# A change to a kernel

A Trainium2 kernel in raw Bass. Each change is traced through the code before it is run; then its result is given, and at the end why.

## The inputs

From the reference program:

~~~python
kernel_name = 'mk_adaln_d1_jaxref_r4_982c0a'
~~~

The reference program's inputs, by name, type and shape:

~~~text
L0_attn_hidden_states: float32 [4, 1024, 512]
L0_attn_Wq: float32 [2048, 512]
L0_attn_bq: float32 [2048]
L0_attn_Wk: float32 [512, 512]
L0_attn_bk: float32 [512]
L0_attn_Wv: float32 [512, 512]
L0_attn_bv: float32 [512]
L0_attn_Wo: float32 [512, 2048]
L0_ffn_Wg_s: float32 [512, 352]
L0_ffn_Wu_s: float32 [512, 352]
L0_ffn_Wd_s: float32 [352, 512]
L0_ffn_Wg: float32 [8, 512, 352]
L0_ffn_Wu: float32 [8, 512, 352]
L0_ffn_Wd: float32 [8, 352, 512]
L0_ffn_Wr: float32 [512, 8]
L0_ffn_br: float32 [8]
L0_ffn_rb: float32 [8]
L0_c: float32 [4, 512]
L0_wmod: float32 [512, 3072]
~~~

## The kernel

This version passes the check below. Parts that the changes do not touch are left out, as marked.

~~~python
from contextlib import ExitStack
import numpy as np
import concourse.bass as bass
from concourse import mybir
F32 = mybir.dt.float32
F32R = mybir.dt.float32r
I32 = mybir.dt.int32
U32 = mybir.dt.uint32
ALU = mybir.AluOpType
ACT = mybir.ActivationFunctionType
AX_X = mybir.AxisListType.X
P = 128
B, S, D = 4, 1024, 512
HEADS, KVH = 16, 4
GROUP = HEADS // KVH
KC = D // P
BLK = 512
TB = BLK // P
BB = S // BLK
TPB = S // P
TOK = B * S
TILES = TOK // P
EXPERTS, TOPK, FF = 8, 2, 352
# ... lines 24 to 29 left out
class Count:
    def __init__(self, sem, head):
        self.sem = sem
        self.head = head
    def start(self, eng):
        eng.sem_inc(self.sem, self.head)
    def wait(self, eng, n):
        eng.wait_ge(self.sem, n + self.head)
# ... lines 38 to 55 left out
def setup(nc, io, keep):
    with Stage(nc, "set") as ctx:
        sem = ctx.sem
# ... lines 59 to 111 left out
        def _(dve):
# ... lines 113 to 132 left out
            for n, v in enumerate((R_GA, R_GB)):
# ... lines 134 to 138 left out
                dve.scalar_tensor_tensor(rows[:, v], sgn[:, n], -1.0, mag[:, n], ALU.add, ALU.mult).then_inc(rows_done, 1)
        @block.tensor
        def _(pe):
            pe.wait_ge(sc_done, 1)
            pe.wait_ge(wmod_in[0], 16)
            for v in (SA, CA):
                for n in range(KC):
                    at = (v * KC + n) * B
                    for c in range(KC):
                        last = pe.matmul(psC[:, at:at + B], wmod[:, 0, c, v * D + n * P:v * D + (n + 1) * P],
# ... lines 149 to 156 left out
def keys_values(nc, io, keep):
    with Stage(nc, "kv") as ctx:
        sem, count = ctx.sem, ctx.count
# ... lines 160 to 167 left out
        st = sb("st", [P, TB, 6])
# ... lines 169 to 195 left out
        bn_done, ag_done, var_done = count("bn_done"), count("ag_done", 1), count("var_done")
# ... lines 197 to 217 left out
        def _(sp):
# ... lines 219 to 230 left out
            with sp.Fori(0, B - 1) as i:
# ... lines 232 to 240 left out
        def _(pool):
            wql_done.start(pool)
            for n in range(HEADS // QW):
# ... lines 244 to 252 left out
        def _(act):
# ... lines 254 to 302 left out
            with act.Fori(0, B - 1) as i:
# ... lines 304 to 306 left out
        def _(dve):
            def front_stats(g):
                dve.wait_ge(x_in, 16 * (g + 1))
                ag_done.wait(dve, TB * g)
                for j in range(TB):
                    dve.bn_stats(st[:, j], xt[:, j]).then_inc(bn_done.sem, 1)
                bn_done.wait(dve, TB * (g + 1))
                nmr_done.wait(dve, g)
                dve.memset(spare[:, :], 0.0)
                for j in range(TB):
                    dve.bn_aggr(mv[:, j], st[:, j]).then_inc(ag_done.sem, 1)
                ag_done.wait(dve, TB * (g + 1))
# ... lines 319 to 324 left out
            def front_split(g, b, q, chunks):
                for c in chunks:
                    tr_done.wait(dve, KC * g + c + 1)
                    lo_done.wait(dve, KC * g + c - 1)
                    dve.tensor_scalar(hf[:, c % 2], psT[c % 2][:, :], keep["modc"][:, b, CA, c:c + 1],
                                      keep["modc"][:, b, SA, c:c + 1], ALU.mult, ALU.add).then_inc(hf_done.sem, 1)
# ... lines 331 to 334 left out
            def tile(t, tt):
                k_mm.wait(dve, t + 1)
                er_done.wait(dve, t)
                dve.tensor_tensor(kb[:, :], psK[tt % 2][:, :], bkv[:, 0], ALU.add).then_inc(kb_done.sem, 1)
                v_mm.wait(dve, t + 1)
                v_lo.wait(dve, t)
                dve.tensor_tensor(vf[:, :], psV[:, :], bkv[:, 1], ALU.add).then_inc(vb_done.sem, 1)
                er_done.wait(dve, t + 1)
                k_lo.wait(dve, t)
                dve.tensor_tensor(kf[:, :], ek[:, :], rk[:, :], ALU.add).then_inc(k_done.sem, 1)
# ... lines 345 to 351 left out
            def sums(i):
# ... lines 353 to 358 left out
                for n in range(2):
                    pair = psKV[n][:, :].rearrange("p (h w d) -> p h w d", h=2, w=2)
                    last = dve.tensor_tensor(keep["kvT"][:, i, 2 * n * P:2 * (n + 1) * P].rearrange("p (h d) -> p h d", h=2),
                                             kvs[:, n], pair[:, :, 1], ALU.add)
# ... lines 363 to 370 left out
            for x in (hf_done, lo_done, kb_done, vb_done, k_done, k_lo, v_lo, sums_done, ag_done, nmr_done):
# ... lines 372 to 388 left out
            with dve.Fori(0, B - 1) as i:
# ... lines 390 to 392 left out
        def _(pe):
# ... lines 394 to 413 left out
            def sums(t, tt):
# ... lines 415 to 418 left out
                for h in range(KVH):
                    at = slice(h * P, (h + 1) * P)
                    ps = psKV[h // 2][:, 2 * P * (h % 2):2 * P * (h % 2 + 1)]
                    pe.matmul(ps, v[:, 0, at], k[:, :, at], start=(first and h % 2 == 0), stop=False,
                              skip_group_check=True)
                    pe.matmul(ps[:, P:2 * P], v[:, 1, at], k[:, 0, at], start=False, stop=end,
# ... lines 425 to 432 left out
                    last = pe.transpose(psS[:, h * P:(h + 1) * P], ksb[:, h * P:(h + 1) * P], keep["ident"][:, :])
                last.then_inc(ks_mm.sem, 1)
            for x in (tr_done, kv_mm, v_mm):
                x.start(pe)
            front_transpose(0, range(KC))
            def batch(i, last):
                for q in range(BB):
                    for j in range(TB):
                        tt = q * TB + j
                        t = TPB * i + tt
                        if j == 0:
                            lo_done.wait(pe, KC * (BB * i + q + 1))
                        tile(t, q, j)
                        if tt == 1:
                            sums_done.wait(pe, 5 * i)
                        if tt >= 1:
                            sums(t - 1, tt - 1)
                        ahead = not (last and q == BB - 1)
                        if ahead and j in (1, 2):
                            front_transpose(BB * i + q + 1, range(2 * (j - 1), 2 * j))
                sums(TPB * i + TPB - 1, TPB - 1)
                key_columns(i)
            with pe.Fori(0, B - 1) as i:
                batch(i, False)
            batch(B - 1, True)
def queries(nc, io, keep):
    with Stage(nc, "q") as ctx:
        sem, count = ctx.sem, ctx.count
        def sb(name, shape, dt=F32):
            return ctx.enter_context(nc.sbuf_tensor(name, shape, dt))
        def psum(name, shape):
            return ctx.enter_context(nc.psum_tensor(name, shape, F32))
        STEPS = HEADS * BB
        WR = 2
        hT = [sb(f"qhT{q}", [P, 2, KC, BLK], F32R) for q in range(BB)]
        bq = sb("bq", [P, HEADS])
        gate = sb("gate", [P, D])
        kvb = sb("kvb", [P, D])
        wo = [sb(f"wo{n}", [P, D]) for n in range(WR)]
        w2f = sb("w2f", [P, D])
        w2 = [sb(f"w2_{n}", [P, 2, D + 2], F32R) for n in range(2)]
        bqn = sb("bqn", [P, HEADS])
        uq = sb("uq", [P, BLK])
        eq = sb("eq", [P, 2, BLK])
        rq = sb("rq", [P, 2, BLK])
        qf = sb("qf", [P, 2, BLK])
        qr = sb("qr", [P, 2, 2, BLK], F32R)
        nrm = sb("nrm", [P, 2, TB])
        rn = sb("rn", [P, 2, TB])
        xin = sb("xin", [P, BB, TB, D])
        acc = sb("acc", [P, BB, TB, D])
        st = sb("st2", [P, TPB, 6])
        spare = sb("spare2", [P, 1])
        mvb = sb("mvb", [P, TPB, 2])
        mv = sb("mv2", [P, B, TPB, 2])
        sd = sb("sd2", [P, B, TPB])
        HD = D // 2
        psQ = psum("psQ", [P, BLK])
        psO1 = psum("psO1", [P, TB, HD])
        psO2 = psum("psO2", [P, TB, D])
        psW = psum("psW", [P, D])
        bq_in, gate_in = sem("bq_in"), sem("gate_in")
        wo_in = [sem(f"wo_in{n}") for n in range(WR)]
        hT_in = [sem(f"hT_in{q}") for q in range(BB)]
        xin_in = sem("xin_in")
        acc_out = [sem(f"acc_out{q}") for q in range(BB)]
        acc_stored = count("acc_stored", BB)
        bn_done, ag_done, mv_done = count("bn_done2"), count("ag_done2", 1), count("mv_done2", 1)
        var_done, sd_done, rstd_done, nmr_done = sem("var2_done"), sem("sd2_done"), sem("rstd2_done"), sem("nmr2_done")
        kvb_done = count("kvb_done")
        w2_mm = count("w2_mm", WR)
        w2f_done, w2_hi, w2_lo = count("w2f_done", 1), count("w2_hi"), count("w2_lo", 1)
        q_mm = count("q_mm", BB)
        bqn_done = sem("bqn_done")
        u_done, r_done = count("u_done"), count("r_done", 1)
        er_done, qf_done = count("eqrq_done", 3), count("qf_done", 3)
        q_hi, q_lo = count("q_hi"), count("q_lo", 2)
        nrm_done, rn_done = count("nrm_done"), count("rn_done", 2)
        o_mm = count("o_mm", 2 * TB + 1)
        acc_done = count("acc_done", TB * STEPS)
# ... lines 513 to 518 stand in the diff
                w2_mm.wait(sp, HEADS * i + h - WR + 1)
                sp.dma_start(wo[h % WR][:, :], io["woT"][:, h]).then_inc(wo_in[h % WR], 16)
            def load_h(i, q):
                q_mm.wait(sp, STEPS * i - (BB - 1) + q)
                sp.dma_start(hT[q][:, :, :, :].bitcast(F32), io["hTs"][BB * i + q]).then_inc(hT_in[q], 16)
            sp.dma_start(bq[:, :], io["bq"]).then_inc(bq_in, 16)
            with sp.Fori(0, B) as i:
                w2f_done.wait(sp, HEADS * i)
                sp.dma_start(gate[:, :], io["modrows"][R_GA, i].partition_broadcast(P)).then_inc(gate_in, 16)
                for h in range(WR):
                    load_wo(i, h)
                for q in range(BB):
                    load_h(i, q)
                acc_done.wait(sp, TB * STEPS * i - TB * (STEPS - BB))
                for q in range(BB):
                    sp.dma_start(xin[:, q], x_blocks[BB * i + q]).then_inc(xin_in, 16)
                for h in range(WR, HEADS):
                    load_wo(i, h)
        @block.scalar
        def _(act):
            def w2_split(i, h):
                w2f_done.wait(act, HEADS * i + h + 1)
                o_mm.wait(act, TB * (STEPS * i + BB * (h - 1)))
                act.activation(w2[h % 2][:, 0, 0:D], w2f[:, :], ACT.Copy).then_inc(w2_hi.sem, 1)
            def exps(i, s):
                n, h = STEPS * i + s, s // BB
                q_mm.wait(act, n + 1)
                er_done.wait(act, n)
                qf_done.wait(act, n - 1)
                act.activation(uq[:, :], psQ[:, :], ACT.Relu, bias=bqn[:, h:h + 1], scale=-1.0)\
                   .then_inc(u_done.sem, 1)
                act.activation(rq[:, s % 2], psQ[:, :], ACT.Relu, bias=bq[:, h:h + 1]).then_inc(r_done.sem, 1)
                u_done.wait(act, n + 1)
                act.activation(eq[:, s % 2], uq[:, :], ACT.Exp, scale=-1.0).then_inc(er_done.sem, 1)
            def upper(i, s):
                n = STEPS * i + s
                qf_done.wait(act, n + 1)
                o_mm.wait(act, TB * (n - 1))
                act.activation(qr[:, s % 2, 0], qf[:, s % 2], ACT.Copy).then_inc(q_hi.sem, 1)
            for x in (r_done, er_done):
                x.start(act)
# ... lines 560 to 577 stand in the diff
        def _(dve):
            def w2_gate(i, h):
                w2_mm.wait(dve, HEADS * i + h + 1)
                w2_lo.wait(dve, HEADS * i + h)
                dve.tensor_tensor(w2f[:, :], psW[:, :], gate[:, :], ALU.mult).then_inc(w2f_done.sem, 1)
            def w2_split(i, h):
                w2_hi.wait(dve, HEADS * i + h + 1)
                if h % GROUP < 2:
                    cols = slice(2 * (h // GROUP), 2 * (h // GROUP) + 2)
                    dve.tensor_scalar_mul(w2[h % 2][:, 0, D:D + 2], keep["ks_hi"][:, i, cols].bitcast(F32), 1.0)
                    dve.tensor_scalar_mul(w2[h % 2][:, 1, D:D + 2], keep["ks_lo"][:, i, cols].bitcast(F32), 1.0)
                dve.tensor_tensor(w2[h % 2][:, 1, 0:D], w2f[:, :], w2[h % 2][:, 0, 0:D].bitcast(F32),
                                  ALU.subtract).then_inc(w2_lo.sem, 1)
            def square(i, s):
                n = STEPS * i + s
                er_done.wait(dve, n + 1)
                q_lo.wait(dve, n - 1)
                dve.tensor_tensor(qf[:, s % 2], eq[:, s % 2], rq[:, s % 2], ALU.add)\
                   .then_inc(qf_done.sem, 1)
            def lower(i, s):
                n = STEPS * i + s
                q_hi.wait(dve, n + 1)
                dve.tensor_tensor(qr[:, s % 2, 1], qf[:, s % 2], qr[:, s % 2, 0].bitcast(F32),
                                  ALU.subtract).then_inc(q_lo.sem, 1)
            def norms(i, s):
                n = STEPS * i + s
                o_mm.wait(dve, TB * (n + 1))
                rn_done.wait(dve, n - 1)
                dve.tensor_scalar_add(nrm[:, s % 2], psO2[:, :, HD], NORM_EPS).then_inc(nrm_done.sem, 1)
                nrm_done.wait(dve, n + 1)
                acc_done.wait(dve, TB * (n - 1))
                dve.reciprocal(rn[:, s % 2], nrm[:, s % 2]).then_inc(rn_done.sem, 1)
            def add(i, s):
                n, q = STEPS * i + s, s % BB
                rn_done.wait(dve, n + 1)
                if s < BB:
                    acc_stored.wait(dve, BB * (i - 1) + q + 1)
                    dve.wait_ge(xin_in, 16 * BB * (i + 1))
                else:
                    acc_done.wait(dve, TB * (n - 1))
                base = xin if s < BB else acc
                for j in range(TB):
                    for half, ps in ((slice(0, HD), psO1[:, j]), (slice(HD, D), psO2[:, j, 0:HD])):
# ... lines 621 to 662 stand in the diff
            dve.wait_ge(sd_done, 1)
            dve.reciprocal(keep["rstd2"][:, :, :], sd[:, :, :]).then_inc(rstd_done, 1)
            dve.wait_ge(rstd_done, 1)
            dve.scalar_tensor_tensor(keep["nmr2"][:, :, :], mean, -1.0, keep["rstd2"][:, :, :], ALU.mult, ALU.mult)\
               .then_inc(nmr_done, 1)
        @block.tensor
        def _(pe):
            def query(i, s):
                n, h, q = STEPS * i + s, s // BB, s % BB
                if s < BB:
                    pe.wait_ge(hT_in[q], 16 * (i + 1))
                r_done.wait(pe, n)
                todo = [(w, a, c) for c in range(KC) for w, a in ((0, 0), (0, 1), (1, 0))]
                for m, (w, a, c) in enumerate(todo):
                    wt = keep["wq_lo" if w else "wq_hi"]
                    last = pe.matmul(psQ[:, :], wt[:, h, c], hT[q][:, a, c],
                                     start=(m == 0), stop=(m == len(todo) - 1))
                last.then_inc(q_mm.sem, 1)
            def weight(i, h):
                pe.wait_ge(wo_in[h % WR], 16 * (HEADS // WR * i + h // WR + 1))
                w2f_done.wait(pe, HEADS * i + h)
                g = h // GROUP
                pe.matmul(psW[:, :], kvb[:, g * P:(g + 1) * P], wo[h % WR][:, :], start=True, stop=True)\
                  .then_inc(w2_mm.sem, 1)
            def output(i, s):
                n, h = STEPS * i + s, s // BB
                q_lo.wait(pe, n + 1)
                w2_lo.wait(pe, HEADS * i + h + 1)
                for j in range(TB):
                    tok = slice(j * P, (j + 1) * P)
                    if j == 0:
                        acc_done.wait(pe, TB * (n - 1) + 2)
                    elif j == 1 or j == 3:
                        acc_done.wait(pe, TB * (n - 1) + j + 1)
                    elif j == 2:
                        acc_done.wait(pe, TB * n)
                    for half, ps in ((slice(0, HD), psO1[:, j]), (slice(HD, D + 2), psO2[:, j, 0:HD + 2])):
                        for m, (a, w) in enumerate(((0, 0), (0, 1), (1, 0))):
                            last = pe.matmul(ps, qr[:, s % 2, a, tok], w2[h % 2][:, w, half],
                                             start=(m == 0), stop=(m == 2))
# ... lines 703 to 719 stand in the diff
            with pool.Fori(0, B) as i:
                for q in range(BB):
                    acc_done.wait(pool, TB * (STEPS * i + STEPS - BB + q + 1))
                    pool.dma_start(x1_blocks[BB * i + q], acc[:, q]).then_inc(acc_out[q], 16)
                for q in range(BB):
                    pool.wait_ge(acc_out[q], 16 * (i + 1))
                    pool.sem_inc(acc_stored.sem, 1)
GU = 2 * FF
NF = len(FCH)
FPAD = NF * P
SLOTS = TOPK * TILES + EXPERTS
def shared_expert(nc, io, keep):
    with Stage(nc, "sh") as ctx:
        sem, count = ctx.sem, ctx.count
        def sb(name, shape, dt=F32):
            return ctx.enter_context(nc.sbuf_tensor(name, shape, dt))
        def psum(name, shape):
            return ctx.enter_context(nc.psum_tensor(name, shape, F32))
        AHEAD = 3
        XB = 4
        gu_raw = sb("gu_raw", [P, GU])
        gu = sb("gu", [P, 2, KC, GU], F32R)
        dn = sb("dn", [P, 2, NF, D], F32R)
        wr_raw = sb("wr_raw", [P, KC, EXPERTS])
        wr = sb("wr", [P, 2, KC, EXPERTS], F32R)
        rowsb = sb("rowsb", [P, 3, D])
        x1t = sb("x1t", [P, XB, D])
        h2t = sb("h2t", [P, 2, D])
        hTr = sb("hTr", [P, 2, 2, D], F32R)
        act_t = sb("act_t", [P, FPAD])
        aTr = sb("aTr", [P, 2, FPAD], F32R)
        yg = gu_raw[:, 0:D]
        psT = psum("psT_", [P, D])
        psL = psum("psL", [P, D])
        psG = psum("psG", [P, D])
        psU = psum("psU", [P, D])
        psA = psum("psA", [P, D])
        psY = [psum(f"psY{n}", [P, D]) for n in range(2)]
        gu_in = [sem(f"gu_in{c}") for c in range(KC)]
        dn_in = [sem(f"dn_in{c}") for c in range(NF)]
        wr_in = sem("wr_in")
        raw_hi, raw_lo, wr_hi, wr_lo = sem("raw_hi"), sem("raw_lo"), sem("wr_hi"), sem("wr_lo")
        pad_done = sem("pad_done")
        norm_rows_in, gate_in = sem("norm_rows_in"), sem("gate_in_")
        x_in = [sem(f"x1_in{n}") for n in range(XB)]
        h2_out = [sem(f"h2_out{n}") for n in range(2)]
        xs_out = [sem(f"xs_out{n}") for n in range(XB)]
        z_done, sc_done, h2_done = count("z2_done"), count("sc2_done", 1), count("h2_done", 1)
        t_mm, hi_done, lo_done = count("t_mm", 2), count("hi2_done"), count("lo2_done", 1)
        l_mm = count("l_mm")
        g_mm, u_mm = count("g_mm"), count("u_mm", 2)
        sil_done, a_done = count("sil_done", 1), count("a_done", 1)
        ta_mm, ahi_done, alo_done = count("ta_mm", 1), count("ahi_done"), count("alo_done", 1)
        y_mm = count("y_mm", 1)
        yg_done, xs_done = count("yg_done", 2), count("xs_done", 2)
        logits_done = sem("logits_done")
        x1_tiles = io["x1"].rearrange("(t p) d -> t p d", p=P)
        xs_tiles = io["xs"].rearrange("(t p) d -> t p d", p=P)
        h2_tiles = io["h2"].rearrange("(t p) d -> t p d", p=P)
        block = ctx.block()
        def slots(eng, step):
            with eng.Fori(0, B - 1) as i:
                for tt in range(TPB):
                    step(i, tt, False)
            for tt in range(TPB):
                step(B - 1, tt, True)
        def in_range(tt, ahead, last):
            return not last or tt + ahead < TPB
        @block.sync
        def _(sp):
            def load_x(i, tt):
                t = TPB * i + tt
                n = (tt + XB) % XB
                sp.wait_ge(xs_out[n], 16 * ((TPB // XB) * i + tt // XB + 1))
                sp.dma_start(x1t[:, n], x1_tiles[t]).then_inc(x_in[n], 16)
            def store_h2(i, tt):
                t = TPB * i + tt
                h2_done.wait(sp, t + 1)
                sp.dma_start(h2_tiles[t], h2t[:, tt % 2]).then_inc(h2_out[tt % 2], 16)
            def norm_rows(i):
# ... lines 800 to 844 left out
        def _(act):
# ... lines 846 to 852 left out
            def upper(i, tt):
                t = TPB * i + tt
                t_mm.wait(act, t + 1)
                u_mm.wait(act, t - 1)
                act.activation(hTr[:, tt % 2, 0], psT[:, :], ACT.Copy).then_inc(hi_done.sem, 1)
# ... lines 858 to 867 left out
            def step(i, tt, last):
                upper_a(i, tt)
                if in_range(tt, 2, last):
                    upper(*ahead(i, tt, 2))
# ... lines 872 to 887 left out
            upper(0, 0)
            norm(0, 2)
            upper(0, 1)
# ... lines 891 to 893 left out
        def _(dve):
            def modulate(i, tt):
# ... lines 896 to 901 left out
                dve.tensor_tensor(h2t[:, tt % 2], h2t[:, tt % 2], rowsb[:, 0], ALU.add).then_inc(h2_done.sem, 1)
            def lower(i, tt):
                hi_done.wait(dve, TPB * i + tt + 1)
                dve.tensor_tensor(hTr[:, tt % 2, 1], psT[:, :], hTr[:, tt % 2, 0].bitcast(F32), ALU.subtract)\
                   .then_inc(lo_done.sem, 1)
# ... lines 907 to 915 left out
            def add(i, tt):
                t = TPB * i + tt
                y_mm.wait(dve, t + 1)
                xs_done.wait(dve, t)
                if tt == 0:
                    dve.wait_ge(gate_in, 16 * (i + 1))
                dve.tensor_tensor(yg, psY[tt % 2][:, :], rowsb[:, 2], ALU.mult).then_inc(yg_done.sem, 1)
                yg_done.wait(dve, t + 1)
                dve.tensor_tensor(x1t[:, tt % XB], yg, x1t[:, tt % XB], ALU.add).then_inc(xs_done.sem, 1)
            def step(i, tt, last):
                lower_a(i, tt)
                if in_range(tt, 2, last):
                    lower(*ahead(i, tt, 2))
# ... lines 929 to 932 left out
                add(i, tt)
# ... lines 934 to 949 left out
            lower(0, 0)
            modulate(0, 2)
            lower(0, 1)
# ... lines 953 to 1025 left out
def route(nc, io, keep):
    with Stage(nc, "rt") as ctx:
        sem = ctx.sem
# ... lines 1029 to 1050 left out
        before = sb("before", big)
# ... lines 1052 to 1058 left out
        slot = sb("slot", [P, TOPK, TILES])
# ... lines 1060 to 1103 left out
        def _(dve):
            at = [0]
            def then(ins):
                at[0] += 1
                ins.then_inc(d, 1)
                dve.wait_ge(d, at[0])
# ... lines 1110 to 1120 left out
            then(dve.tensor_tensor(bias[:, :], bias2[:, 0], bias2[:, 1], ALU.add))
            dve.tensor_tensor(lg[:, :, :], keep["logits"][:, :, :], over_tiles(bias), ALU.add).then_inc(lg_done, 1)
# ... lines 1123 to 1125 left out
            for k in range(TOPK):
# ... lines 1127 to 1131 left out
                if k == 0:
                    then(dve.scalar_tensor_tensor(pr[:, :, :], oh[0][:, :, :], -2.0, pr[:, :, :], ALU.mult, ALU.add))
            dve.tensor_tensor(mask[:, :, :], oh[0][:, :, :], oh[1][:, :, :], ALU.add).then_inc(mask_done, 1)
            then(dve.tensor_tensor(den[:, :], top[:, 0], top[:, 1], ALU.add))
# ... lines 1136 to 1142 left out
            while step < TILES:
                a, b = scan[n], scan[1 - n]
                then(dve.tensor_tensor(b[:, step:], a[:, step:], a[:, :TILES - step], ALU.add))
# ... lines 1146 to 1154 left out
            while step < EXPERTS:
                a, b = ends[m], ends[1 - m]
                then(dve.tensor_tensor(b[:, step:], a[:, step:], a[:, :EXPERTS - step], ALU.add))
# ... lines 1158 to 1163 left out
            then(dve.tensor_tensor(place[:, :, :], before[:, :, :], over_tiles(base), ALU.add))
            then(dve.tensor_tensor(place[:, :, :], place[:, :, :],
                                   psB[:, 0:TE].rearrange("p (t e) -> p t e", e=EXPERTS), ALU.add))
            for k in range(TOPK):
                then(dve.tensor_tensor(prod[:, :, :], place[:, :, :], oh[k][:, :, :], ALU.mult))
                then(dve.reduce_sum(slot[:, k], prod[:, :, :], AX_X))
            then(dve.tensor_copy(keep["slot_i"][:, :], slot[:, :, :].rearrange("p k t -> p (k t)")))
# ... lines 1171 to 1181 left out
            with dve.Fori(0, PAIRS // RING) as i:
# ... lines 1183 to 1192 left out
        def _(pe):
# ... lines 1194 to 1207 left out
            with pe.Fori(1, PAIRS // RING) as i:
# ... lines 1209 to 1213 left out
def routed_experts(nc, io, keep):
    with Stage(nc, "re") as ctx:
        sem, count = ctx.sem, ctx.count
# ... lines 1217 to 1245 left out
        def slots(eng, step):
            with eng.Fori(0, SLOTS // U - 1) as i:
# ... lines 1248 to 1256 left out
        def _(sp):
            for n in range(U):
                sp.sem_inc(y_out[n], 16)
            with sp.Fori(0, SLOTS // U) as i:
# ... lines 1261 to 1266 left out
        def _(pool):
            idx_done.start(pool)
            with pool.Fori(0, SLOTS // U) as i:
# ... lines 1270 to 1382 left out
def combine(nc, io, keep):
    with Stage(nc, "cb") as ctx:
        sem, count = ctx.sem, ctx.count
# ... lines 1386 to 1407 left out
        def _(sp):
# ... lines 1409 to 1423 left out
            with sp.Fori(0, B - 1) as i:
# ... lines 1425 to 1429 left out
        def _(pool):
            with pool.Fori(0, TILES // U) as i:
# ... lines 1432 to 1444 left out
        def _(act):
            with act.Fori(0, B // 2) as i:
# ... lines 1447 to 1456 left out
        def _(dve):
            for x in (t2_done, t3_done, sum_done):
                x.start(dve)
            with dve.Fori(0, B // 2) as i:
                for q in range(2):
                    dve.wait_ge(gate_in[q], 16 * (i + 1))
                    for tt in range(TPB):
# ... lines 1464 to 1466 left out
                        dve.scalar_tensor_tensor(t2[:, tt % 2], yk[:, tt % U, 1], keep["w"][:, 1, bass.ds(t, 1)],
                                                 t1[:, tt % 2], ALU.mult, ALU.add).then_inc(t2_done.sem, 1)
# ... lines 1469 to 1473 left out
                        dve.tensor_tensor(xs[:, tt % U], t3[:, tt % 2], xs[:, tt % U], ALU.add).then_inc(sum_done.sem, 1)
def block_program(nc, io):
    with ExitStack() as ctx:
# ... lines 1477 to 1490 left out
        with ExitStack() as attn:
# ... lines 1492 to 1497 left out
            keep["wq_hi"] = ab("wq_hi", [P, HEADS, KC, P], F32R)
            keep["wq_lo"] = ab("wq_lo", [P, HEADS, KC, P], F32R)
# ... lines 1500 to 1518 left out
def kernel(**inputs):
# ... lines 1520 to 1522 left out
    laid_out = {
        "x": a["attn_hidden_states"].reshape(TOK, D),
        "wqT": chunked(a["attn_Wq"].T).reshape(P, KC, HEADS, P).transpose(0, 2, 1, 3),
        "bq": a["attn_bq"].reshape(HEADS, P).T,
# ... lines 1527 to 1529 left out
        "woT": a["attn_Wo"].T.reshape(HEADS, P, D).transpose(1, 0, 2),
# ... lines 1531 to 1552 left out
~~~

## The check

Each version is built for the chip and then run in the instruction-level simulator with its race detector on. The run must end, and the outputs must be finite and agree with the reference within bounds. A version can fail by a data race, a semaphore race, a deadlock, NaN or inf, wrong values, a read of memory that it has not written, or a refusal by the build. The simulator fills memory that was never written with NaN and refuses most reads of bytes that still belong to an earlier tile.

## Change 1, to the kernel above

~~~diff
--- before.py
+++ after.py
@@ -513,6 +513,18 @@
         block = ctx.block()
         x_blocks = io["x"].rearrange("(g j p) d -> g p j d", j=TB, p=P)
         x1_blocks = io["x1"].rearrange("(g j p) d -> g p j d", j=TB, p=P)
+        def batches(eng, slot):
+            with eng.Fori(0, B - 1) as i:
+                for s in range(STEPS):
+                    slot(i, s, False)
+            for s in range(STEPS):
+                slot(B - 1, s, True)
+        def later(i, s, n, last):
+            if last and s + n >= STEPS:
+                return []
+            return [(i + (s + n) // STEPS, (s + n) % STEPS)]
+        def next_head(i, s, last):
+            return [(j, t // BB) for j, t in later(i, s, BB, last) if t % BB == 0]
         @block.sync
         def _(sp):
             def load_wo(i, h):
@@ -560,18 +572,18 @@
             act.wait_ge(bq_in, 16)
             act.mul(bqn[:, :], bq[:, :], -1.0).then_inc(bqn_done, 1)
             act.wait_ge(bqn_done, 1)
-            with act.Fori(0, B) as i:
-                exps(i, 0)
-                w2_split(i, 0)
-                upper(i, 0)
-                exps(i, 1)
-                for s in range(STEPS):
-                    if s + 1 < STEPS:
-                        upper(i, s + 1)
-                    if s % BB == 0 and s // BB + 1 < HEADS:
-                        w2_split(i, s // BB + 1)
-                    if s + 2 < STEPS:
-                        exps(i, s + 2)
+            def slot(i, s, last):
+                for at in later(i, s, 1, last):
+                    upper(*at)
+                for at in later(i, s, 2, last):
+                    exps(*at)
+                for at in next_head(i, s, last):
+                    w2_split(*at)
+            exps(0, 0)
+            w2_split(0, 0)
+            upper(0, 0)
+            exps(0, 1)
+            batches(act, slot)
             act.wait_ge(var_done, 1)
             act.activation(sd[:, :, :], sd[:, :, :], ACT.Sqrt).then_inc(sd_done, 1)
         @block.vector
@@ -621,42 +633,49 @@
                         last = dve.scalar_tensor_tensor(acc[:, q, j, half], ps, rn[:, s % 2, j:j + 1],
                                                         base[:, q, j, half], ALU.mult, ALU.add)
                     last.then_inc(acc_done.sem, 1)
-            for x in (ag_done, mv_done, w2f_done, w2_lo, qf_done, q_lo, rn_done, acc_done):
-                x.start(dve)
-            with dve.Fori(0, B) as i:
+            def next_sums(i):
                 w2_mm.wait(dve, HEADS * i)
                 dve.tensor_scalar_mul(kvb[:, :], keep["kvT"][:, i], 1.0).then_inc(kvb_done.sem, 1)
                 dve.wait_ge(gate_in, 16 * (i + 1))
-                w2_gate(i, 0)
-                square(i, 0)
-                w2_split(i, 0)
-                lower(i, 0)
-                square(i, 1)
-                for s in range(STEPS):
-                    if s:
-                        norms(i, s - 1)
-                        add(i, s - 1)
-                    if s + 1 < STEPS:
-                        lower(i, s + 1)
-                    if s % BB == 0 and s // BB + 1 < HEADS:
-                        w2_gate(i, s // BB + 1)
-                        w2_split(i, s // BB + 1)
-                    if s + 2 < STEPS:
-                        square(i, s + 2)
-                norms(i, STEPS - 1)
-                add(i, STEPS - 1)
-                acc_done.wait(dve, TB * STEPS * (i + 1))
+            def stats(i, q):
+                acc_done.wait(dve, TB * (STEPS * i + STEPS - BB + q + 1))
                 ag_done.wait(dve, TPB * i)
+                for j in range(TB):
+                    dve.bn_stats(st[:, q * TB + j], acc[:, q, j]).then_inc(bn_done.sem, 1)
+            def aggregate(i):
                 mv_done.wait(dve, i)
-                for q in range(BB):
-                    for j in range(TB):
-                        dve.bn_stats(st[:, q * TB + j], acc[:, q, j]).then_inc(bn_done.sem, 1)
                 bn_done.wait(dve, TPB * (i + 1))
                 dve.memset(spare[:, :], 0.0)
                 for t in range(TPB):
                     dve.bn_aggr(mvb[:, t], st[:, t]).then_inc(ag_done.sem, 1)
                 ag_done.wait(dve, TPB * (i + 1))
                 dve.tensor_copy(mv[:, i], mvb[:, :, :]).then_inc(mv_done.sem, 1)
+            for x in (ag_done, mv_done, w2f_done, w2_lo, qf_done, q_lo, rn_done, acc_done):
+                x.start(dve)
+            def slot(i, s, last):
+                for at in later(i, s, 1, last):
+                    lower(*at)
+                if s == STEPS - BB + 1 and not last:
+                    next_sums(i + 1)
+                for at in next_head(i, s, last):
+                    w2_gate(*at)
+                for at in later(i, s, 2, last):
+                    square(*at)
+                for at in next_head(i, s, last):
+                    w2_split(*at)
+                norms(i, s)
+                add(i, s)
+                if s >= STEPS - BB:
+                    stats(i, s - (STEPS - BB))
+                if s == STEPS - 1:
+                    aggregate(i)
+            next_sums(0)
+            w2_gate(0, 0)
+            square(0, 0)
+            w2_split(0, 0)
+            lower(0, 0)
+            square(0, 1)
+            batches(dve, slot)
             mv_done.wait(dve, B)
             mean, var = mv[:, :, :, 0], mv[:, :, :, 1]
             dve.tensor_scalar_add(sd[:, :, :], var, LN_EPS).then_inc(var_done, 1)
@@ -703,17 +722,19 @@
                     last.then_inc(o_mm.sem, 1)
             for x in (w2_mm, q_mm, o_mm):
                 x.start(pe)
-            with pe.Fori(0, B) as i:
-                query(i, 0)
-                kvb_done.wait(pe, i + 1)
-                weight(i, 0)
-                query(i, 1)
-                for s in range(STEPS):
-                    if s % BB == 0 and s // BB + 1 < HEADS:
-                        weight(i, s // BB + 1)
-                    if s + 2 < STEPS:
-                        query(i, s + 2)
-                    output(i, s)
+            def slot(i, s, last):
+                for j, h in next_head(i, s, last):
+                    if h == 0:
+                        kvb_done.wait(pe, j + 1)
+                    weight(j, h)
+                for at in later(i, s, 2, last):
+                    query(*at)
+                output(i, s)
+            query(0, 0)
+            kvb_done.wait(pe, 1)
+            weight(0, 0)
+            query(0, 1)
+            batches(pe, slot)
         @block.gpsimd
         def _(pool):
             acc_stored.start(pool)
~~~

### Trace

**Step 1. Hunks in order.**
- Hunk 1 adds `batches`, `later` and `next_head`. These touch indices only: (i, s) and (j, head).
- Hunk 2 (ScalarE) removes the per-batch prologue. It runs one prologue, then `slot`, in the order `upper`, `exps`, `w2_split`. It touches qr, uq, rq, eq, w2 and the semaphores q_hi, u_done, r_done, er_done, w2_hi.
- Hunk 3 (VectorE) adds `next_sums`, `stats`, `aggregate` and a `slot` with norms/add of slot s inside the same slot. It touches kvb, gate, psW, w2f, w2, qf, qr, nrm, rn, acc, st, mvb, mv and kvb_done, gate_in, bn_done, ag_done, mv_done.
- Hunk 4 (TensorE) pipelines `weight` and `query` over the batch edge. It touches psW, psQ, psO1, psO2, kvb_done, w2_mm, q_mm and o_mm.
- The sync and gpsimd loops are unchanged.

**Step 2. Numbers for the helpers.** BB = 1024 // 512 = 2, TB = 4, HEADS = 16, STEPS = 32, WR = 2. `next_head(i, s, last)` takes t = (s + 2) % 32 and keeps it when t % 2 == 0.
- s = 0 gives (i, 1).
- s = 14 gives (i, 8).
- s = 28 gives (i, 15).
- s = 30 gives t = 0, so (i + 1, 0).
- s = 31 gives t = 1, so nothing.
- With last set, s = 30 and s = 31 give empty lists.

`later(i, 30, 2)` is (i + 1, 0), and `later(i, 31, 1)` is also (i + 1, 0). Both sides of the edge are covered once, so no index is skipped or repeated.

**Step 3. First slots, ordinary heads.** Does the new order on ScalarE and VectorE still progress? At i = 0, s = 0:
- TensorE runs `weight(0, 1)`. This needs w2f_done 1, and `w2_gate(0, 0)` in the prologue gives it.
- TensorE runs `query(0, 2)`. This needs r_done 2, and `exps(0, 1)` gives it.
- TensorE runs `output(0, 0)`. This needs q_lo 1 and w2_lo 1, both from the prologue.
- ScalarE `upper(0, 1)` needs qf_done 2 from the prologue `square(0, 1)`.
- ScalarE `exps(0, 2)` needs q_mm 3 and qf_done 1.
- ScalarE `w2_split(0, 1)` needs w2f_done 2 and o_mm 0.
- VectorE runs `lower(0, 1)`, `w2_gate(0, 1)` on w2_mm 2, `square(0, 2)` on er_done 3 and q_lo 1, `w2_split(0, 1)` on w2_hi 2, then `norms(0, 0)` on o_mm 4.

Each of these is supplied by an earlier item on another engine, so slot 0 completes.

**Step 4. A middle slot, s = 14.** `w2_split(0, 8)` on ScalarE waits `o_mm.wait(act, TB * (STEPS * i + BB * (h - 1)))`, which is 4·14 = 56. That means outputs 0 to 13 are finished. Head 6, the last user of w2[0], covers s = 12 and 13, so overwriting it is ordered. `upper(0, 15)` waits 4·14 as well, and qr[1] was last read by output 13. `square(0, 16)` waits q_lo 15, so qf[0] was already consumed by `lower` 14. VectorE's D:D+2 columns come after w2_hi, which carries the same o_mm condition. No unordered pair appears here.

**Step 5. Output banks.** psO1 is 4·256·4 bytes = two banks, psO2 is four, and psQ and psW are one each, eight in all. Could `norms(s)` in the same slot meet `output(s + 1)`? `norms` waits o_mm 4(n + 1). The next output's j = 0 waits `acc_done.wait(pe, TB * (n - 1) + 2)`, which add(s) raises only after norms(s). For j = 1 the threshold is again the j = 1 add, for j = 2 all four adds, so the shared psO1 banks are free. The existing thresholds keep TensorE and VectorE apart.

**Step 6. Sync loop near the edge.** The gate load for i = 1 waits `w2f_done.wait(sp, HEADS * i)` = 16, reached by `w2_gate(0, 15)` at slot 28. `load_wo(1, 0)` needs w2_mm 15 and `load_wo(1, 1)` needs 16. `weight(0, 15)` at slot 28 gives the latter. `load_h(1, 0)` needs q_mm 31 and `load_h(1, 1)` needs 32, given by queries 30 and 31 in slots 28 and 29. So the loads for batch 1 can all land before slot 30, and the loader blocks nothing.

**Step 7. Where does kvb for the next batch come from?** TensorE in `slot` has
`if h == 0: kvb_done.wait(pe, j + 1)` and then `weight(j, h)`.
From Step 2 this occurs at s = 30, with j = i + 1. For i = 0 it waits for a kvb_done count of 2.

The only increment is in `next_sums`, at `dve.tensor_scalar_mul(kvb[:, :], ...).then_inc(kvb_done.sem, 1)`. It is called once before the loop, and in `slot` under `if s == STEPS - BB + 1 and not last:`. STEPS - BB + 1 = 32 - 2 + 1 = 31, one slot later than s = 30.

**Step 8. Can VectorE reach slot 31 without the weight?** In VectorE's slot 30 the s == 31 test is false, and the next lines are
`for at in next_head(i, s, last): w2_gate(*at)`.
That calls `w2_gate(1, 0)`, whose first line is `w2_mm.wait(dve, HEADS * i + h + 1)` = 17. Weights (0, 0) to (0, 15) supply 16. The seventeenth is `weight(1, 0)`, which sits behind TensorE's kvb_done wait for 2. kvb_done stands at 1 from `next_sums(0)`.

Does a head value rescue it? w2_mm has head WR, started by `x.start(pe)` and added back in `wait`, so the comparison is still 17 against 16. kvb_done is declared without a head and is not in any start list. If the unseen default were nonzero with no start, even the first wait would fail, so it offers no rescue.

VectorE waits for TensorE's weight, and TensorE waits for VectorE's slot 31. Both are in-order streams here, so neither can skip ahead. ScalarE finishes `upper(0, 31)` and then stops in `exps(1, 0)`, since `query(1, 0)` is behind the weight.

**Step 9. Remaining places.** `stats(i, q)` waits the acc_done value of its own add, and its st slots are guarded by ag_done TPB·i. `aggregate` waits bn_done TPB·(i + 1) and mv_done i. Adds of the next batch come later on VectorE, and overwriting acc for q waits acc_stored. VectorE operands here are the same tiles and dtypes as before, and no tile is added, so no space question arises. Nothing in slots 0 to 29 uses the moved batch-edge code.

**Step 10. Weighing.** The one fault found is certain on every schedule: in the first trip, i = 0, at slot 30, TensorE needs kvb_done 2 while VectorE needs w2_mm 17. No race or bad value was found before that point. The forecast is a circular wait between VectorE and TensorE, so the run should stop without finishing.

Verdict before the run: it deadlocks (chance of passing: 2 in 100).

### Result

The version deadlocked.

~~~text
DeadlockException: Deadlock detected!
simulate(): machine quiescent with 5 timeline(s) still parked — deadlock:
  Core 0: DVE waits for PE, PE waits for DVE.
  The program has branches, so an instruction said to be still to come may never run.
  Core 0: DVE is stuck at I-4339 (RegisterAlu, just before kernel.py:594): q_w2_mm (Sem175) is 18 and must be >= 19. PE I-5308 (Matmult, kernel.py:704) adds 1 on each pass of its loop, and PE is stuck in that loop at I-13492; 30 more instructions would add to it.
  Core 0: PE is stuck at I-13492 (FusedRegOps, just before kernel.py:704): q_kvb_done (Sem174) is 1 and must be >= 2. DVE I-4398 (TensorScalarPtr, kernel.py:638) would add 1, but comes 33 instructions after I-4339, where DVE is stuck.
  Core 0: ACT is stuck at I-2846 (EventSemaphore, just before kernel.py:560): q_q_mm (Sem179) is 34 and must be >= 35. PE I-5325 (Matmult, kernel.py:697) adds 1 on each pass of its loop, and PE is stuck in that loop at I-13492; 61 more instructions would add to it.
  Core 0: SP is stuck at I-2176 (DMACopy, kernel.py:532): q_w2_mm (Sem175) is 18 and must be >= 19. PE I-5308 (Matmult, kernel.py:704) adds 1 on each pass of its loop, and PE is stuck in that loop at I-13492; 30 more instructions would add to it.
  Core 0: PL is stuck at I-13498 (FusedRegOps, just before kernel.py:744): q_acc_done (Sem190) is 248 and must be >= 252. DVE I-3338 (TensorScalarPtr, kernel.py:633) adds 1 on each pass of its loop, and DVE is stuck in that loop at I-4339; 255 more instructions would add to it.
~~~

## Trying a fix

Steps 7 and 8 found this fault: DVE holds q_w2_mm at 18 against 19, which is 16 against 17 plus head WR, while PE holds q_kvb_done at 1 against 2. The repair must put `next_sums(i + 1)` before `w2_gate(i + 1, 0)`, in slot 30.

~~~diff
--- before.py
+++ after.py
@@ -656,5 +656,5 @@
                 for at in later(i, s, 1, last):
                     lower(*at)
-                if s == STEPS - BB + 1 and not last:
+                if s == STEPS - BB and not last:
                     next_sums(i + 1)
                 for at in next_head(i, s, last):
~~~

In slot 30 `next_sums(i + 1)` now precedes `w2_gate`. Its waits need the sixteenth weight of the batch, issued in slot 28, and the next gate row, whose load needs the `w2_gate` of slot 28. Both also protect the old kvb and gate. The new risk is a race or stall further along the batch edge, which the deadlock hid; the counts for acc, hT, w2 and the statistics appear to hold there. Chance of passing: 92 in 100.

The patched version passed the check.

The run confirms the order within slot 30 and bears out that no race or later stall was hidden; it was not run on a chip. The patch cures the fault and gives up none of the change. "must put ... in slot 30" is too narrow: by the code any place on VectorE after `w2_gate(0, 15)` in slot 28 and before `w2_gate(1, 0)` would do. "Both also protect" is wrong for gate: the loader's `w2f_done` wait protects it.

## Why change 1 failed

An increment placed after a blocked wait in the same in-order instruction stream cannot release that wait; the rule comes from the code and the message. Before the change, VectorE refilled `kvb` at the head of each batch, ahead of `w2_gate(i, 0)`. The Trainium skill's page on debugging hangs names unsatisfiable semaphore waits as a cause, so a chip would likely hang too; not run.

The trace in hindsight. The forecast was right, and Steps 7 and 8 decided it.

Step 6 is false where it says "the loads for batch 1 can all land before slot 30". `load_wo(1, 2)` waits for w2_mm 16 + 2 - 2 + 1 = 17, and that count first comes from `weight(1, 0)` in slot 30. SP is reported stuck on that semaphore.

Step 3's last sentence is too broad: the q_lo 1 that `square(0, 2)` waits for comes from VectorE's own `lower(0, 0)`, not from another engine; slot 0 still completes.

Step 8 left the unseen default head of `count` open; the reported kvb_done values settle it as 0. The result also confirms ScalarE's stop in `exps(1, 0)`: 33 plus head 2 is the reported 35. The patched version then passed with the batch edge still pipelined.

To carry over. When a per-batch prologue is folded into a software-pipelined loop, compute the slot where each engine first needs the next batch's buffer, and check that its producer is issued before any wait on its own engine that depends on that consumer.
